# A change to a kernel

A Trainium2 kernel in raw Bass. Each change is traced through the code before it is run; then its result is given, and at the end why.

## The inputs

From the reference program:

~~~python
kernel_name = 'mk_gps_d1_gnn_r8_dc9ed9'
~~~

The reference program's inputs, by name, type and shape:

~~~text
x: float32 [6250, 256]
src: int32 [100000]
dst: int32 [100000]
L0_gnn_W: float32 [256, 256]
L0_gnn_b: float32 [256]
L0_mix_wq: float32 [256, 256]
L0_mix_bq: float32 [256]
L0_mix_wk: float32 [256, 256]
L0_mix_bk: float32 [256]
L0_mix_wv: float32 [256, 256]
L0_mix_bv: float32 [256]
L0_mix_wo: float32 [256, 256]
L0_mix_bo: float32 [256]
L0_ffn_gate_w: float32 [256, 8]
L0_ffn_gate_b: float32 [8]
L0_ffn_w1: float32 [8, 256, 1024]
L0_ffn_b1: float32 [8, 1024]
L0_ffn_w2: float32 [8, 1024, 256]
L0_ffn_b2: float32 [8, 256]
~~~

## The kernel

This version passes the check below. Parts that the changes do not touch are left out, as marked.

~~~python
from contextlib import ExitStack
import concourse.bass as bass
from concourse import mybir
F32 = mybir.dt.float32
F16 = mybir.dt.float16
I32 = mybir.dt.int32
ALU = mybir.AluOpType
ACT = mybir.ActivationFunctionType
AX = mybir.AxisListType.X
P = 128
D = 256
DK = D // P
# ... lines 13 to 17 left out
N = 6250
NT = -(-N // P)
# ... lines 20 to 34 left out
EBLK = -(-ECP // P)
# ... lines 36 to 40 left out
NX = 8
F = 1024
FC = F // P
# ... lines 44 to 49 stand in the diff
RB = 6
RING_X = -(-(RQ - FIRST) * G * D // DX) - 1
# ... lines 52 to 56 left out
T0 = 8
LEAD = 3
END = NT + BEHIND
J0 = END - T0
PLANNED = J0 + LEAD
JB = 4
FB = 4
PB = 8
GW = D + NX
BIG = 1.0e6
EPS = 1e-5
PAD_DST = 100000.0
MAGIC = 1.5 * 2.0 ** 23
# ... lines 70 to 76 stand in the diff
    w1_v = w1.rearrange("e (k p) f -> (e k) p f", p=P)
    with ExitStack() as ctx:
        def sb(name, shape, dt=F32):
            return ctx.enter_context(nc.sbuf_tensor(name, shape, dt))
# ... lines 81 to 99 left out
        iota_row = upper_of(P)
# ... lines 101 to 120 left out
        jrow = part_of(JB * ROW).rearrange("p (a d) -> p a d", a=JB)
# ... lines 122 to 126 left out
        fin = part_of(FB * D).rearrange("p (a d) -> p a d", a=FB)
        b2r = part_of(D)
# ... lines 129 to 147 left out
        gcon = sb("gcon", [P, 2, NX])
        xgs = sb("xgs", [P, NT, NX])
        std = sb("std", [P, NT])
        bqs = sb("bqs", [P, DK])
        gbs = sb("gbs", [P, NX])
# ... lines 153 to 157 left out
        expert_m8 = sb("expert_m8", [P, NX])
# ... lines 159 to 163 left out
        chunk_id = sb("chunk_id", [P, EBLK])
        chunk_i = sb("chunk_i", [P, EBLK], I32)
        lohi = sb("lohi", [NT, 2])
        new_col = sb("new_col", [NT, 1])
        spans = sb("spans", [1, 2, 64], I32)
        words = spans[0:1, 0, :]
# ... lines 170 to 176 stand in the diff
        sel_f = onehot[:, :, :, :].rearrange("p a b c -> p (a b c)").bitcast(F32)
        tile_iota = sb("tile_iota", [P, P])
        mv = sel_f[:, 0:2 * NT].rearrange("p (t a) -> p t a", a=2)
        rstd = sel_f[:, 2 * NT:3 * NT]
        iota_i = tile_iota[:, :].bitcast(I32)
# ... lines 182 to 184 left out
        rows_sb = sb("rows_sb", [P, RB, ROW])
        empty = rows_sb[:, 0, :]
        row_at = sb("row_at", [P, RB], I32)
        jtok = sb("jtok", [P, FB], I32)
        lg = sb("lg", [P, 5, NX])
# ... lines 190 to 204 stand in the diff
        pQ = bank("pQ")
        pH0 = bank("pH0")
        pH1 = bank("pH1")
        pY = bank("pY")
        pX = bank("pX")
        names = """w_in wg_ok w_late w_more w_big consts iota_ok ident_ok e_src e_dst e_padded e_f32 e_ps e_copied e_bound e_bt e_lohi
          e_rowps e_row e_newps e_new e_baseps spans_ok idx_ok x_pad zeroed tab_st rows_z ln_stats ln_std ln_rs ln_xn ln_xv
          xt_ps xt_sb ln_hi ln_dif ln_lo gw_wide gw_sb gc_in gc_ps gc_ok k_ps kb_ok ke_ok kk_ok kv_used gs_ok gt_ps gt_ok
# ... lines 213 to 219 stand in the diff
        x_in = [sem(f"x_in{i}") for i in range(BATCHES)]
        block = ctx.enter_context(nc.Block())
        class Chain:
            def __init__(self, eng, s, at=0):
                self.eng, self.s, self.n, self.at = eng, s, 0, at
            def __call__(self, ins):
                ins.then_inc(self.s, 1)
                self.n += 1
                self.eng.wait_ge(self.s, self.at + self.n)
            def mark(self, ins):
                ins.then_inc(self.s, 1)
                self.n += 1
            def wait(self):
                self.eng.wait_ge(self.s, self.at + self.n)
        def hold(eng, name):
            eng.sem_inc(S[name], 1)
# ... lines 236 to 241 left out
        def keys_ps(t):
            return (pT, pQ, pX, pY)[t % KB][:, 0:GW]
        def normed(eng, t):
            i, j = t // NB, t % NB
            if j < HALF_B:
                eng.wait_ge(S["ln_xn"], i * HALF_B + j + 1)
# ... lines 248 to 255 stand in the diff
                t0, n = i * NB, len(batch_tiles(i))
# ... lines 257 to 276 left out
            sp.dma_start(wks[:, :, D:GW], gate_w.rearrange("(k p) n -> p k n", p=P)).then_inc(S["w_late"], 16)
# ... lines 278 to 284 left out
            with nc.allow_non_contiguous_dma(reason="bias columns"):
# ... lines 286 to 288 left out
            sp.dma_start(bvs[0:1, :], bv.rearrange("(a n) -> a n", a=1)).then_inc(S["w_more"], 16)
# ... lines 290 to 296 stand in the diff
            sp.dma_start(xres, x_t[0, :, :]).then_inc(S["xr_in"], 16)
            def load_res(t, last=False):
                sp.wait_ge(S["tb_ok"], t)
                hold(sp, "sp_hold")
                if last:
                    sp.dma_start(xres[0:LAST, :], x[(NT - 1) * P:N, :]).then_inc(S["xr_in"], 16)
                else:
                    sp.dma_start(xres, x_t[bass.ds(t, 1), :, :].rearrange("t p d -> p (t d)")).then_inc(S["xr_in"], 16)
            def store_x1(t, last=False):
                sp.wait_ge(S["x1_ok"], t + 1)
                hold(sp, "sp_hold")
                if last:
                    sp.dma_start(out[(NT - 1) * P:N, :], rows_sb[0:LAST, t % RB, 0:D]).then_inc(S["row_st"], 16)
                else:
                    sp.dma_start(out_t[bass.ds(t, 1), :, :].rearrange("t p d -> p (t d)"),
                                 rows_sb[:, bass.ds(t % RB, 1), 0:D].rearrange("p a d -> p (a d)")).then_inc(S["row_st"], 16)
# ... lines 313 to 315 left out
            def load_rows(j, scattered, first=False):
                sp.wait_ge(S["plan_ok"], j + 1)
                hold(sp, "sp_hold")
                tile = load_plan(sp, j, 0)
                sp.wait_ge(S["scat_done"], scattered)
# ... lines 321 to 326 left out
                sp.dma_start(jrow[:, bass.ds(j % JB, 1), :].rearrange("p a d -> p (a d)"),
                             rows_t[bass.ds(tile, 1), :, :].rearrange("t p d -> p (t d)")).then_inc(S["j_in"], 16)
            def load_weights(j, first=False):
                e = load_plan(sp, j, 1)
                for h, (used, name) in enumerate((("h0_ps", "w1a_in"), ("h1_ps", "w1b_in"))):
# ... lines 332 to 334 left out
                    sp.dma_start(w1b[:, h, :, :], w1_v[bass.ds(e * DK, DK), :, h * 512:h * 512 + 512].rearrange("k p f -> p k f")).then_inc(S[name], 16)
            def load_bias(j, first=False):
                e = load_plan(sp, j, 1)
                if not first:
                    sp.wait_ge(S["y_sb"], j)
                    hold(sp, "sp_hold")
                sp.dma_start(b2r, b2[bass.ds(e, 1), :].broadcast_to([P, D])).then_inc(S["b2_in"], 16)
            def load_out(e):
                sp.dma_start(w2s[:, bass.ds(e * FC * D, FC * D)].rearrange("p (c d) -> p c d", c=FC),
                             w2[bass.ds(e, 1), :, :].rearrange("e (c p) d -> p (e c) d", p=P)).then_inc(S["w_big"], 16)
            def step(t, rows=True, weights=True, bias=True, big=False):
                if not isinstance(t, int) or 1 <= t <= NT:
                    store_x1(t - 1, isinstance(t, int) and t == NT)
                if rows:
                    load_rows(t - T0 + 2, t * 16 - 16, rows == "first")
                if not isinstance(t, int) or t + 1 < NT:
                    load_res(t + 1, isinstance(t, int) and t + 1 == NT - 1)
                if weights:
                    load_weights(t - T0 + 1, weights == "first")
                if bias:
                    load_bias(t - T0, bias == "first")
                if big:
                    load_out(t)
                if not isinstance(t, int) or 1 <= t <= NT:
                    stored(t - 1)
# ... lines 360 to 375 left out
            end = sp.value_load(last_job, min_val=J0, max_val=J0 + NX * JOBS)
# ... lines 377 to 379 left out
            sp.wait_ge(S["fin_sc"], end * 16 + 32)
# ... lines 381 to 383 left out
        def _(g):
            g.memset(edges[:, 0:ESTG].bitcast(I32), int(PAD_DST)).then_inc(S["e_padded"], 1)
            g.memset(edges[:, ESTG:2 * ESTG].bitcast(I32), 0).then_inc(S["e_padded"], 1)
            g.memset(xall[:, NT - 1, 0:D], 0.0).then_inc(S["x_pad"], 1)
            g.iota(iota_i, [[1, P]], base=0, channel_multiplier=0).then_inc(S["iota_ok"], 1)
            g.iota(chunk_i[:, :], [[P, EBLK]], base=0, channel_multiplier=1).then_inc(S["iota_ok"], 1)
            g.memset(ident[:, :], 0.0).then_inc(S["consts"], 1)
            g.memset(tri[:, :], 1.0).then_inc(S["consts"], 1)
# ... lines 392 to 412 stand in the diff
                    g.tensor_scalar(xall[:, t, 0:D], xall[:, t, 0:D], mv[:, t, 0:1], rstd[:, t:t + 1],
                                    ALU.subtract, ALU.mult).then_inc(S["ln_xn"], 1)
# ... lines 415 to 423 left out
            def finish(j):
                g.wait_ge(S["fin_sc"], j * 16 + 16)
                g.sem_inc(S["fin_free"], 1)
                g.wait_ge(S["fin_ok"], j + 1)
                hold(g, "pool_hold")
                def send(b):
                    g.indirect_dma_start(out[:, :], bass.IndirectOffsetOnAxis(ap=jtok[:, b:b + 1], axis=0),
                                         fin[:, b, :], None,
                                         bounds_check=N - 1, oob_is_err=False).then_inc(S["fin_sc"], 16)
                pick((g.snap(j % FB), 0), FB, send)
            def event(t, done_r):
                g.wait_ge(S["scat_done"], t * 16 + 16)
                g.sem_inc(S["row_free"], 1)
                g.wait_ge(S["row_ok"], t + 1)
# ... lines 438 to 444 stand in the diff
                    g.reg_add(done_r, done_r, 1)
                    g.sem_inc(S["pool_hold"], 1)
            def load_end(reg, t):
                g.load(reg, words[0:1, bass.ds(t, 1)])
                w = g.snap(reg)
                g.reg_mov(reg, w // PACK + w % PACK)
                g.reg_add(reg, reg, -1)
            def events(tile, tend, done_r, f):
                with g.While(lambda: g.snap(tend) < f - LAG):
# ... lines 454 to 460 left out
            def copy_idx(i, half):
                o = half * HALF
                g.tensor_copy(idx[:, o:o + HALF], src_t[:, bass.ds((i % TURNS) * IDX + o, HALF)]).then_inc(S["idx_ok"], 1)
            def gather(i, q, tile=None, tend=None, done_r=None):
# ... lines 465 to 474 left out
                for j in range(G):
                    g.indirect_dma_start(gathered[:, s * G + j, :], None, table[:, :],
                                         bass.IndirectOffsetOnAxis(ap=idx[:, q * G + j:q * G + j + 1], axis=0)).then_inc(landed[s], 16)
# ... lines 478 to 502 left out
            end = g.value_load(last_job, min_val=J0, max_val=J0 + NX * JOBS)
# ... lines 504 to 506 left out
        def _(a):
# ... lines 508 to 510 left out
            a.dma_start(w_last, gnn_w[DC:D, :].broadcast_to([P, D])).then_inc(S["w_in"], 16)
            a.dma_start(wos[:, :, 0:D], wo.rearrange("(k p) n -> p k n", p=P)).then_inc(S["w_in"], 16)
# ... lines 513 to 519 stand in the diff
                a.activation(std[:, t0:t0 + n], mv[:, t0:t0 + n, 1], ACT.Sqrt, bias=eps[:, 0:1]).then_inc(S["ln_std"], 1)
            def columns_out(t):
                a.wait_ge(S["xt_ps"], t + 1)
                a.activation(xts[:, t, :, :].rearrange("p k n -> p (k n)"), turned(t), ACT.Copy).then_inc(S["xt_sb"], 1)
            def high(t):
                normed(a, t)
                a.activation(tall[:, t, 0:DC], xall[:, t, 0:DC], ACT.Copy).then_inc(S["ln_hi"], 1)
            def low(t):
                a.wait_ge(S["ln_dif"], t + 1)
                a.activation(tall[:, t, D:D + DC], dif[:, t % NB, 0:DC], ACT.Copy, scale=LO).then_inc(S["ln_lo"], 1)
            std_(0)
            std_(1)
            for t in range(NT + 2):
# ... lines 533 to 540 left out
                if t == 3 * NB:
                    for w, b in enumerate((pH0, pH1)):
                        a.wait_ge(S["gw_wide"], w + 1)
                        a.activation(turned_w[:, w, :, :].rearrange("p k n -> p (k n)"), b[:, :], ACT.Copy).then_inc(S["gw_sb"], 1)
            def features(t, b):
                a.wait_ge(S["kb_ok"], t + 1)
                a.activation(kr[:, b, :], kb[:, b, :], ACT.Relu)
                a.activation(kb[:, b, :], kb[:, b, :], ACT.Exp).then_inc(S["ke_ok"], 1)
# ... lines 549 to 559 left out
            a.activation(ksr[0:1, :], pX[0:1, 0:D], ACT.Copy).then_inc(S["gt_ok"], 1)
            a.wait_ge(S["m_ps"], 1)
            for k in range(DK):
                a.activation(ms[:, k, :], (pQ, pT)[k][:, 0:GW], ACT.Copy).then_inc(S["ms_ok"], 1)
            def ready(t):
                a.wait_ge(S["rdeg_ok"], t + 1)
                a.sem_inc(S["act_hold"], 1)
                a.activation(ss, pA[:, 0:D], ACT.Copy, scale=rdeg[:, 0:1]).then_inc(S["ah_ok"], 1)
            def query(t, den=True):
                if isinstance(t, int) and t == 0:
                    a.wait_ge(S["qd_ps"], 1)
                else:
                    a.wait_ge(S["qf_ok"], t)
                    a.sem_inc(S["act_hold"], 1)
                    a.wait_ge(S["qd_ps"], t + 1)
                for out_, f in ((qr, ACT.Relu), (qe, ACT.Exp)):
                    for k in range(DK):
                        ins = a.activation(out_[:, k * P:(k + 1) * P], pQ[:, k * P:(k + 1) * P], f, bias=bqs[:, k:k + 1])
                ins.then_inc(S["qe_ok"], 1)
            def divisor(t):
                a.wait_ge(S["qd_ps"], t + 2)
                a.activation(qn, pQ[:, D:2 * D], ACT.Identity, bias=eps[:, 1:2]).then_inc(S["dn_ok"], 1)
            def deviation(t):
                a.wait_ge(S["st_ok"], t + 1)
# ... lines 584 to 596 stand in the diff
                a.activation(cols[:, lo:hi], pT[:, lo:hi], ACT.Copy).then_inc(S["t_sb"], 1)
            def hidden(j):
                e = load_plan(a, j, 1)
                for h, (name, ph) in enumerate((("h0_ps", pH0), ("h1_ps", pH1))):
                    a.wait_ge(S[name], j + 1)
                    for c in range(FC // 2):
# ... lines 603 to 609 stand in the diff
                if inner or t + 1 < NT:
                    query(t + 1)
                if inner or t < NT:
                    divisor(t)
                if turn:
# ... lines 615 to 631 stand in the diff
            a.wait_ge(S["tail_ok"], 1)
# ... lines 633 to 642 stand in the diff
            def turn_edges(a):
                pe.wait_ge(S["e_f32"], a + 1)
                for b in range(EBLK):
                    o = ((pT, pQ), (pX, pY))[a][b // 4][:, (b % 4) * P:(b % 4 + 1) * P]
                    ins = pe.transpose(o, edge_f(a)[:, b, :], ident[:, :])
                ins.then_inc(S["e_ps"], 1)
            def turn(t):
# ... lines 650 to 690 left out
            pe.matmul(pX[0:NT, 0:1], new_row[0:1, 0:NT], ident[0:1, 0:1], start=True, stop=True).then_inc(S["e_newps"], 1)
# ... lines 692 to 714 left out
            with pe.register("held") as at_r, pe.register("pair") as pair_r, pe.register("now") as now_r, pe.register("last") as last_r:
# ... lines 716 to 788 left out
                def expert(j):
                    e = load_plan(pe, j, 1)
                    if not isinstance(j, int) or j >= 1:
                        pe.wait_ge(S["y_sb"], j)
# ... lines 793 to 819 left out
                def step(t, turn=True, work=True, out_=True):
                    inner = not isinstance(t, int)
                    if inner or 1 <= t <= NT:
                        ins = project_sum(t - 1)
                    else:
                        pe.wait_ge(S["t_sb"], t)
                    if inner or 2 <= t:
                        ins = count(t - 2)
                    if inner or t >= 1:
                        ins.then_inc(S["px_ps"], 1)
                    if inner or t < NT:
                        pe.wait_ge(S["qf_ok"], t + 1)
                        pe.sem_inc(S["pe_hold"], 1)
                        if inner or t + 1 < NT:
                            query(t + 1)
                        divisor(t).then_inc(S["qd_ps"], 1)
                    if out_:
                        expert(t - T0 - 1)
                    if work:
                        hidden(t - T0)
                    if inner or t < NT:
                        ins = turn_sums(t)
                    if turn:
                        ins = turn_rows(t - T0 + 1)
                    ins.then_inc(S["t_ps"], 1)
                    if inner or t + 1 < NT:
                        sum_start(load_span(t + 1))
                        sum_rest()
# ... lines 848 to 908 left out
                end = pe.value_load(last_job, min_val=J0, max_val=J0 + NX * JOBS)
                expert(n + (J0 - 2))
                pe.wait_ge(S["t_sb"], end + (END - J0))
# ... lines 912 to 915 left out
        def _(v):
            c = Chain(v, S["dve_c"])
            v.wait_ge(S["iota_ok"], 2)
            c.mark(v.tensor_copy(iota_row[:, :], iota_i))
            c.mark(v.tensor_scalar(expert_m8[:, :], iota_i[:, 0:NX], float(-NX), None, ALU.add))
            c.mark(v.tensor_copy(chunk_id[:, :], chunk_i[:, :]))
            c.mark(v.memset(cnt16[:, :], 0.0))
            v.wait_ge(S["ident_ok"], 2)
# ... lines 924 to 932 stand in the diff
            def edge_limits():
# ... lines 934 to 942 stand in the diff
                b0, b1_ = ((pT, pQ), (pX, pY))[a]
# ... lines 944 to 949 left out
            def rest(t):
# ... lines 951 to 953 left out
                v.tensor_tensor(dif[:, t % NB, 0:DC], xall[:, t, 0:DC], tall[:, t, 0:DC], ALU.subtract).then_inc(S["ln_dif"], 1)
# ... lines 955 to 979 left out
            for i in range(BATCHES):
                t0, n = i * NB, len(batch_tiles(i))
                v.wait_ge(S["ln_std"], i + 1)
                v.reciprocal(rstd[:, t0:t0 + n], std[:, t0:t0 + n]).then_inc(S["ln_rs"], 1)
                v.wait_ge(S["ln_rs"], i + 1)
                for t in batch_tiles(i)[HALF_B:]:
                    v.tensor_scalar(xall[:, t, 0:D], xall[:, t, 0:D], mv[:, t, 0:1], rstd[:, t:t + 1],
                                    ALU.subtract, ALU.mult).then_inc(S["ln_xv"], 1)
# ... lines 988 to 1052 left out
            c(v.tensor_scalar(base_row[0:1, 0:NT], pT[0:1, 0:NT], float(EQ), None, ALU.mult))
            c.mark(v.tensor_tensor(new_row[0:1, 0:NT], lh_row[0:1, 1, 0:NT], lh_row[0:1, 0, 0:NT], ALU.subtract))
            c(v.tensor_tensor(lh_row[0:1, 0, 0:NT], lh_row[0:1, 0, 0:NT], base_row[0:1, 0:NT], ALU.add))
            c.mark(v.scalar_tensor_tensor(words[0:1, 0:NT], lh_row[0:1, 0, 0:NT], float(PACK), new_row[0:1, 0:NT], ALU.mult, ALU.add))
            c.mark(v.tensor_copy(ends[0:1, 0, :], lh_row[0:1, 0, 0:NT]))
            c.mark(v.tensor_tensor(ends[0:1, 2, :], lh_row[0:1, 0, 0:NT], new_row[0:1, 0:NT], ALU.add))
            c.mark(v.scalar_tensor_tensor(ends[0:1, 1, :], new_row[0:1, 0:NT], float(EARLY), lh_row[0:1, 0, 0:NT], ALU.min, ALU.add))
# ... lines 1060 to 1066 stand in the diff
                v.tensor_tensor(kb[:, b, :], keys_ps(t)[:, 0:D], bks, ALU.add).then_inc(S["kb_ok"], 1)
# ... lines 1068 to 1074 stand in the diff
                v.reg_mov(pair_r, 1)
                def one_hot(ch, wait=True):
                    n = v.snap(pair_r)
                    if wait:
                        v.wait_ge(S["oh_slots"], n)
                    v.tensor_tensor(onehot[:, n % OQ, :, :],
                                    tile_iota[:, :].rearrange("p (a n) -> p a n", a=1).broadcast_to([P, G, P]),
                                    dst_t[:, bass.ds(ch % EQ * G, G)].rearrange("p (g a) -> p g a", a=1).broadcast_to([P, G, P]),
                                    ALU.is_equal).then_inc(S["oh_ready"], 1)
# ... lines 1084 to 1089 left out
                def early():
                    one_hots(v.snap(first_r), v.snap(mid_r), wait=False)
                def some():
                    mid, end = v.snap(mid_r), v.snap(end_r)
                    with v.If(mid < end):
                        one_hot(mid)
                        v.reg_add(mid_r, mid_r, 1)
                        v.sem_inc(S["dve_hold"], 1)
                def late():
                    mid, end = v.snap(mid_r), v.snap(end_r)
                    with v.If(mid < end):
                        one_hots(mid, end)
                        v.sem_inc(S["dve_hold"], 1)
                def next_tile(t):
                    load_ends(t + 1)
                    v.wait_ge(S["oh_ready"], v.snap(pair_r))
                    v.sem_inc(S["dve_hold"], 1)
                    p = part("tile_c", t)
# ... lines 1108 to 1115 left out
                def shares(t):
# ... lines 1117 to 1123 left out
                    v.tensor_tensor(qn, qf, qn, ALU.mult).then_inc(S["qn_ok"], 1)
                def degrees(t):
# ... lines 1126 to 1131 left out
                    v.reciprocal(rdeg[:, :], deg[:, :]).then_inc(S["rdeg_ok"], 1)
                def combine(t):
                    v.wait_ge(S["ah_ok"], t + 1)
                    hold(v, "dve_hold")
                    v.scalar_tensor_tensor(ss, pA[:, D:2 * D], rdeg[:, 1:2], ss, ALU.mult, ALU.add).then_inc(S["s_ok"], 1)
# ... lines 1137 to 1140 left out
                def node_out(t):
                    k = part("x1_c", t)
                    v.wait_ge(S["tb_ok"], t + 1)
                    hold(v, "dve_hold")
                    v.wait_ge(S["row_stored"], t + 1)
                    hold(v, "dve_hold")
                    v.wait_ge(S["row_free"], t + 1)
                    hold(v, "dve_hold")
# ... lines 1149 to 1155 stand in the diff
                    assert k.n == K["x1_c"]
                    hold(v, "dve_hold")
                    v.bn_aggr(sc[:, 0:2], stats[:, 0, 0, :]).then_inc(S["st_ok"], 1)
                def route(t):
# ... lines 1160 to 1173 stand in the diff
                def place(t):
                    k = part("place_c", t)
                    v.wait_ge(S["oh_ok"], t + 1)
                    hold(v, "dve_hold")
                    v.wait_ge(S["ex_ok"], t + 1)
                    hold(v, "dve_hold")
                    k.mark(v.reciprocal(rows_sb[:, t % RB, C_PRB:C_PRB + 1], sc[:, 5:6]))
                    v.wait_ge(S["px_ps"], t + 2)
# ... lines 1182 to 1230 stand in the diff
                    v.sem_inc(S["j_free"], 1)
                def step(t, planned=True, job=True):
                    inner = not isinstance(t, int)
                    if inner or t < NT:
                        late()
                        degrees(t)
                    if inner or t + 1 < NT:
                        next_tile(t)
                    if inner or t < NT:
                        combine(t)
                    if inner or 1 <= t <= NT:
                        node_out(t - 1)
                    if inner or t >= 2:
                        place(t - 2)
                    if planned:
                        plan(t - T0 + LEAD, 1.0 if isinstance(t, int) and t == END - 1 else float(P))
                    if inner or t >= 1:
                        v.sem_inc(S["px_free"], 1)
                    if inner or t < NT:
                        shares(t)
                    if inner or t + 1 < NT:
                        queries(t + 1)
                    if inner or t < NT:
                        residual(t)
                    if inner or 1 <= t <= NT:
                        route(t - 1)
                    if job:
                        post(t - T0 - 1)
# ... lines 1259 to 1286 left out
                v.wait_ge(S["ms_ok"], 2)
# ... lines 1288 to 1293 stand in the diff
                v.sem_inc(S["j_free"], JB)
                queries(0)
                some()
                step(0, False, False)
                step(1, False, False)
                with v.Fori(2, T0 - LEAD) as t:
                    step(t, False, False)
                with v.Fori(T0 - LEAD, T0 + 1) as t:
                    step(t, True, False)
                with v.Fori(T0 + 1, NT - 1) as t:
                    step(t)
# ... lines 1305 to 1311 stand in the diff
                c(v.tensor_reduce(sc[0:1, 0:1], lg[0:1, 0, :], AX, ALU.add))
                c.mark(v.tensor_scalar(tail_n, sc[0:1, 0:1], float(LEAD), None, ALU.add))
                c(v.tensor_scalar(last_job, sc[0:1, 0:1], float(J0 + LEAD - 1), None, ALU.add))
                v.sem_inc(S["tail_ok"], 1)
                n = v.value_load(tail_n, min_val=LEAD, max_val=NX * JOBS)
                plan(PLANNED, 1.0)
                plan(PLANNED + 1, 1.0)
                with v.Fori(0, n) as i:
                    post(i + (J0 - 1))
                    plan(i + (PLANNED + 2), 1.0)
                end = v.value_load(last_job, min_val=J0, max_val=J0 + NX * JOBS)
# ... lines 1323 to 1344 left out
~~~

## The check

Each version is built for the chip and then run in the instruction-level simulator with its race detector on. The run must end, and the outputs must be finite and agree with the reference within bounds. A version can fail by a data race, a semaphore race, a deadlock, NaN or inf, wrong values, a read of memory that it has not written, or a refusal by the build. The simulator fills memory that was never written with NaN and refuses most reads of bytes that still belong to an earlier tile. The race detector takes semaphore waits and drains, with what follows from them, as order. Queue order serves between TensorE's matmuls and transposes, except in the row-tile case below; on another engine it does not order a compute instruction's write after an earlier compute instruction's read, whatever the distance. It also counts as data races, when nothing orders them, two engines on one PSUM bank and 32-partition quadrant, reads included; two matmuls from different row tiles of one tiling mode into one bank and quadrant; and two Pool instructions in which different Q7 cores both read or both write the same 16 partitions, the cores being counted from each operand's start partition. A wait on an engine's compute instruction covers its earlier compute instructions. Most reads of SBUF or PSUM bytes last written under another tensor's name are refused, padding included.

## Change 1, to the kernel above

~~~diff
--- before.py
+++ after.py
@@ -44,6 +44,8 @@
 CAP = 977
 SLOTS = 1024
 JOBS = SLOTS // P
+ES = 16
+ROWS = NX * ES * P
 LO = 2048.0
 ROW = D + 4
 C_RSTD, C_NMR, C_PRB, C_TOK = D, D + 1, D + 2, D + 3
@@ -70,7 +72,7 @@
 def gps_block(nc, x, src, dst, gnn_w, gnn_b, wq, bq, wk, bk, wv, bv, wo, bo,
               gate_w, gate_b, w1, b1, w2, b2, out):
     table = nc.dram_tensor("table", [NT * P, 2 * D], F16).ap()
-    rows = nc.dram_tensor("rows", [NX * SLOTS + P, ROW], F32).ap()
+    rows = nc.dram_tensor("rows", [ROWS, ROW], F32).ap()
     rows_t = rows.rearrange("(s p) d -> s p d", p=P)
     x_t = x[0:(NT - 1) * P, :].rearrange("(t p) d -> t p d", p=P)
     out_t = out[0:(NT - 1) * P, :].rearrange("(t p) d -> t p d", p=P)
@@ -170,7 +172,7 @@
         rounds = spans[0:1, 1, 0:1]
         last_job = spans[0:1, 1, 1:2]
         tail_n = spans[0:1, 1, 2:3]
-        planw = sb("planw", [1, PB * 2], I32)
+        planw = sb("planw", [1, PB], I32)
         ends = sb("ends", [1, 3, NT], I32)
         idx = sb("idx", [P, IDX], I32)
         onehot = sb("onehot", [P, OQ, G, P], F16)
@@ -190,15 +192,13 @@
         sc = sb("sc", [P, 12])
         oh16 = sb("oh16", [P, NX], F16)
         cnt16 = sb("cnt16", [P, NX], F16)
-        rn = sb("rn", [P, 2])
         sd = sb("sd", [P, 1])
-        tok = sb("tok", [P, 1])
-        wts = sb("wts", [1, NX + 1])
-        pend = sb("pend", [1, NX + 1])
-        psel = sb("psel", [1, NX + 1])
-        pst = sb("pst", [1, 3, NX + 1])
-        ptmp = sb("ptmp", [1, 2, NX + 1])
-        pout = sb("pout", [1, 4])
+        tok_i = sb("tok_i", [P, NT], I32)
+        neg_inf = sb("neg_inf", [P, 1])
+        first_row = sb("first_row", [1, NX])
+        next_tile_ = sb("next_tile_", [1, NX])
+        pend = sb("pend", [1, 2, NX])
+        pout = sb("pout", [1, 1])
         pA = bank("pA")
         pD = bank("pD")
         pT = bank("pT")
@@ -213,7 +213,7 @@
           kvt_ps kvt_ok m_ps ms_ok bo_in slots relayed oh_slots oh_ready agg_done rdeg_ok ah_ok s_ok xr_in tb_ok
           qd_ps qe_ok qf_ok dn_ok qn_ok px_ps px_free t_ps t_sb x1_ok st_ok sd_ok nmx_ok ex_ok oh_ok row_ok row_st
           row_stored row_free scat_done plan_ok tail_ok w1a_in w1b_in b2_in j_in j_free xj_ok h0_ps h1_ps h_sb y_ps y_sb
-          fin_ok fin_sc fin_free dve_c tile_c agg_c share_c x1_c route_c place_c plan_c post_c sp_hold act_hold dve_hold
+          fin_ok fin_sc fin_free dve_c tile_c agg_c share_c x1_c route_c place_c plan_c post_c b2_ok sp_hold act_hold dve_hold
           pool_hold pe_hold""".split()
         S = {n: sem(n) for n in names}
         landed = [sem(f"landed{j}") for j in range(RQ)]
@@ -248,8 +248,8 @@
             else:
                 eng.wait_ge(S["ln_xv"], i * HALF_B + j - HALF_B + 1)
         def load_plan(eng, j, k):
-            top = NX * SLOTS // P if k == 0 else NX - 1
-            return eng.value_load(planw[0:1, bass.ds(j % PB * 2 + k, 1)], min_val=0, max_val=top)
+            tile = eng.value_load(planw[0:1, bass.ds(j % PB, 1)], min_val=0, max_val=(NX - 1) * ES + JOBS)
+            return tile if k == 0 else eng.snap(tile // ES)
         @block.sync
         def _(sp):
             def load_x(i):
@@ -290,7 +290,7 @@
             sp.dma_start(gbs[:, :], gate_b.partition_broadcast(P)).then_inc(S["w_more"], 16)
             sp.wait_ge(S["rows_z"], 2)
             for i in range(1, NX):
-                sp.dma_start(rows_t[i * JOBS:(i + 1) * JOBS, :, :].rearrange("s p d -> p s d"),
+                sp.dma_start(rows_t[i * ES + 1:i * ES + 1 + JOBS, :, :].rearrange("s p d -> p s d"),
                              empty.rearrange("p (a d) -> p a d", a=1).broadcast_to([P, JOBS, ROW])).then_inc(S["zeroed"], 16)
             sp.wait_ge(S["ms_ok"], 2)
             sp.dma_start(bob, bo.partition_broadcast(P)).then_inc(S["bo_in"], 16)
@@ -392,21 +392,23 @@
             g.memset(c16[:, 1:4, :], 1.0).then_inc(S["consts"], 1)
             g.memset(zero16, 0.0).then_inc(S["consts"], 1)
             g.memset(eps[:, 0:1], EPS).then_inc(S["consts"], 1)
+            g.iota(tok_i[:, :], [[P, NT]], base=0, channel_multiplier=1).then_inc(S["consts"], 1)
+            g.memset(neg_inf[:, :].bitcast(I32), -(1 << 23)).then_inc(S["consts"], 1)
             g.memset(eps[:, 1:2], 1e-6).then_inc(S["consts"], 1)
             g.memset(xall[:, :, D:DX], 1.0).then_inc(S["consts"], 1)
             g.memset(tall[:, :, DC:D], 1.0).then_inc(S["consts"], 1)
             g.memset(tall[:, :, D + DC:2 * D], 0.0).then_inc(S["consts"], 1)
             g.memset(empty[:, 0:C_TOK], 0.0).then_inc(S["rows_z"], 1)
             g.memset(empty[:, C_TOK:ROW].bitcast(I32), N).then_inc(S["rows_z"], 1)
-            g.wait_ge(S["consts"], 9)
+            g.wait_ge(S["consts"], 11)
             g.affine_select(out=ident[:, :], in_=ident[:, :], compare_op=ALU.not_equal, fill=1.0, base=0,
                             pattern=[[-1, P]], channel_multiplier=1).then_inc(S["ident_ok"], 1)
             g.affine_select(out=tri[:, :], in_=tri[:, :], compare_op=ALU.is_ge, fill=0.0, base=0,
                             pattern=[[1, P]], channel_multiplier=-1).then_inc(S["ident_ok"], 1)
             g.wait_ge(S["rows_z"], 2)
-            g.dma_start(rows_t[0:JOBS, :, :].rearrange("s p d -> p s d"),
+            g.dma_start(rows_t[1:1 + JOBS, :, :].rearrange("s p d -> p s d"),
                         empty.rearrange("p (a d) -> p a d", a=1).broadcast_to([P, JOBS, ROW])).then_inc(S["scat_done"], 16)
-            g.dma_start(rows_t[NX * JOBS, :, :], empty).then_inc(S["fin_sc"], 16)
+            g.dma_start(rows_t[0, :, :], empty).then_inc(S["fin_sc"], 16)
             for i in range(BATCHES):
                 g.wait_ge(S["ln_rs"], i + 1)
                 for t in batch_tiles(i)[0:HALF_B]:
@@ -438,7 +440,7 @@
                 hold(g, "pool_hold")
                 def send(b):
                     g.indirect_dma_start(rows[:, :], bass.IndirectOffsetOnAxis(ap=row_at[:, b:b + 1], axis=0), rows_sb[:, b, :], None,
-                                         bounds_check=NX * SLOTS - 1, oob_is_err=False).then_inc(S["scat_done"], 16)
+                                         bounds_check=ROWS - 1, oob_is_err=False).then_inc(S["scat_done"], 16)
                 pick((g.snap(t % RB), 0), RB, send)
                 with g.If(T0 - 1 < t):
                     finish(g.snap(done_r))
@@ -513,7 +515,7 @@
             a.dma_start(gws[:, :, :], gate_w.rearrange("(k p) n -> p k n", p=P)).then_inc(S["w_in"], 16)
             with nc.allow_non_contiguous_dma(reason="bias columns"):
                 a.dma_start(gbias[:, :], bo.rearrange("(k p) -> p k", p=P)).then_inc(S["w_in"], 16)
-            a.wait_ge(S["consts"], 9)
+            a.wait_ge(S["consts"], 11)
             def std_(i):
                 t0, n = i * NB, len(batch_tiles(i))
                 a.wait_ge(S["ln_stats"], i + 1)
@@ -584,13 +586,18 @@
                 a.activation(sd[:, 0:1], sc[:, 1:2], ACT.Sqrt, bias=eps[:, 0:1]).then_inc(S["sd_ok"], 1)
             def softmax(t):
                 a.wait_ge(S["nmx_ok"], t + 1)
-                a.activation(lg[:, 1, :], lg[:, 0, :], ACT.Exp, bias=sc[:, 4:5], accum_out=sc[:, 5:6]).then_inc(S["ex_ok"], 1)
+                a.activation(rows_sb[:, t % RB, C_TOK:C_TOK + 1].bitcast(I32), tok_i[:, bass.ds(t, 1)], ACT.Copy)
+                a.activation(lg[:, 1, :], lg[:, 0, :], ACT.Exp, bias=sc[:, 4:5], scale=-1.0, accum_out=sc[:, 5:6]).then_inc(S["ex_ok"], 1)
             def job_rows(j):
                 a.wait_ge(S["j_in"], j * 16 + 16)
                 a.sem_inc(S["act_hold"], 1)
                 a.activation(xj, jrow[:, j % JB, 0:D], ACT.Identity,
                              scale=jrow[:, j % JB, C_RSTD:C_RSTD + 1],
                              bias=jrow[:, j % JB, C_NMR:C_NMR + 1]).then_inc(S["xj_ok"], 1)
+            def job_bias(j):
+                a.wait_ge(S["b2_in"], j * 16 + 16)
+                a.sem_inc(S["act_hold"], 1)
+                a.activation(b2r, b2r, ACT.Copy, scale=jrow[:, j % JB, C_PRB:C_PRB + 1]).then_inc(S["b2_ok"], 1)
             def columns(t, node, job):
                 a.wait_ge(S["t_ps"], t + 1)
                 lo, hi = 0 if node else D, 2 * D if job else D
@@ -603,7 +610,7 @@
                         ins = a.activation(hs[:, h * FC // 2 + c, :], ph[:, c * P:(c + 1) * P], ACT.Relu,
                                            bias=b1s[:, bass.ds(e * FC + h * FC // 2 + c, 1)])
                     ins.then_inc(S["h_sb"], 1)
-            def step(t, turn=True, work=True):
+            def step(t, turn=True, work=True, out_=True):
                 inner = not isinstance(t, int)
                 if inner or t < NT:
                     ready(t)
@@ -615,17 +622,20 @@
                     job_rows(t - T0 + 1)
                 if inner or 1 <= t <= NT:
                     deviation(t - 1)
+                if out_:
+                    job_bias(t - T0 - 1)
                 if work:
                     hidden(t - T0)
                 columns(t, inner or t < NT, turn)
                 if inner or 1 <= t <= NT:
                     softmax(t - 1)
             query(0)
-            step(0, False, False)
+            step(0, False, False, False)
             with a.Fori(1, T0 - 1) as t:
-                step(t, False, False)
-            step(T0 - 1, True, False)
-            with a.Fori(T0, NT - 1) as t:
+                step(t, False, False, False)
+            step(T0 - 1, True, False, False)
+            step(T0, True, True, False)
+            with a.Fori(T0 + 1, NT - 1) as t:
                 step(t)
             for t in range(NT - 1, END):
                 step(t)
@@ -633,10 +643,13 @@
             n = a.value_load(tail_n, min_val=LEAD, max_val=NX * JOBS)
             with a.Fori(0, n - 1) as i:
                 job_rows(i + (J0 + 1))
+                job_bias(i + (J0 - 1))
                 hidden(i + J0)
                 columns(i + END, False, True)
             end = a.value_load(last_job, min_val=J0, max_val=J0 + NX * JOBS)
+            job_bias(n + (J0 - 2))
             hidden(end)
+            job_bias(end)
         @block.tensor
         def _(pe):
             pe.wait_ge(S["ident_ok"], 2)
@@ -924,9 +937,6 @@
             c.mark(v.tensor_copy(tri16, tri[:, :]))
             c.mark(v.memset(ks[:, :, :], 0.0))
             c.mark(v.memset(spans[:, :, :], 1 << 30))
-            c.mark(v.memset(pend[:, :], float(P)))
-            c.mark(v.memset(pst[:, 0, :], 0.0))
-            c.mark(v.memset(pst[:, 2, NX:NX + 1], 0.0))
             def edge_values(a):
                 v.wait_ge(S[("e_dst", "e_src")[a]], 48)
                 v.tensor_copy(edge_f(a).rearrange("p b e -> p (b e)"), edge_f(a).bitcast(I32).rearrange("p b e -> p (b e)")).then_inc(S["e_f32"], 1)
@@ -934,9 +944,8 @@
                 v.wait_ge(S["e_f32"], 2)
                 c.mark(v.tensor_reduce(cmin[:, :], edge_f(0), AX, ALU.min))
                 c(v.tensor_reduce(cmax[:, :], edge_f(0), AX, ALU.max))
-                c.mark(v.tensor_scalar(wts[0:1, :], iota_row[0:1, 0:NX + 1], -1.0, float(NX + 1), ALU.mult, ALU.add))
-                c.mark(v.tensor_scalar(pst[0:1, 1, :], iota_row[0:1, 0:NX + 1], float(JOBS), None, ALU.mult))
-                c.mark(v.tensor_copy(pst[0:1, 2, 0:NX], iota_row[0:1, 0:NX]))
+                c.mark(v.tensor_scalar(first_row[0:1, :], iota_row[0:1, 0:NX], float(ES * P), float(P), ALU.mult, ALU.add))
+                c.mark(v.tensor_scalar(next_tile_[0:1, :], iota_row[0:1, 0:NX], float(ES), 1.0, ALU.mult, ALU.add))
             def edge_columns(a):
                 v.wait_ge(S["e_ps"], a + 1)
                 t = (dst_t, src_t)[a]
@@ -1060,7 +1069,7 @@
             c(v.tensor_scalar(rounds, base_row[0:1, NT - 1:NT], 1.0 / BODY, float(TURNS), ALU.mult, ALU.add))
             v.sem_inc(S["spans_ok"], 1)
             c.mark(v.tensor_copy(tile_iota[:, :], iota_row[:, :]))
-            c(v.tensor_copy(tok[:, :], chunk_id[:, 0:1]))
+            c(v.tensor_scalar(gcon[:, 0, :], gcon[:, 0, :], -1.0, None, ALU.mult))
             def keys(t, b):
                 v.wait_ge(S["k_ps"], t + 1)
                 c.mark(v.scalar_tensor_tensor(xgs[:, t, :], keys_ps(t)[:, D:GW], std[:, t:t + 1], xgs[:, t, :], ALU.mult, ALU.add))
@@ -1068,7 +1077,7 @@
             def features(t, b):
                 v.wait_ge(S["ke_ok"], t + 1)
                 v.scalar_tensor_tensor(kr[:, b, :], kb[:, b, :], 1.0, kr[:, b, :], ALU.min, ALU.add).then_inc(S["kk_ok"], 1)
-            K = {"agg_c": 2, "share_c": 1, "x1_c": 2, "route_c": 8, "place_c": 10, "tile_c": 1, "plan_c": 8, "post_c": 6}
+            K = {"agg_c": 2, "share_c": 1, "x1_c": 2, "route_c": 6, "place_c": 6, "tile_c": 1, "plan_c": 5, "post_c": 4}
             def part(name, t):
                 return Chain(v, S[name], t * K[name])
             with v.register("pair_v") as pair_r, v.register("first") as first_r, v.register("early_end") as mid_r, v.register("end") as end_r:
@@ -1149,7 +1158,7 @@
                     v.wait_ge(S["px_ps"], t + 1)
                     hold(v, "dve_hold")
                     v.tensor_tensor(rows_sb[:, t % RB, 0:D], pX[:, 0:D], tb, ALU.add).then_inc(S["x1_ok"], 1)
-                    k.mark(v.tensor_tensor(lg[:, 4, :], pX[:, D:GW], xgs[:, t, :], ALU.add))
+                    k.mark(v.scalar_tensor_tensor(lg[:, 4, :], pX[:, D:GW], -1.0, xgs[:, t, :], ALU.mult, ALU.subtract))
                     v.wait_ge(S["x1_ok"], t + 1)
                     hold(v, "dve_hold")
                     k(v.bn_stats(stats[:, 0, 0, :], rows_sb[:, t % RB, 0:D]))
@@ -1160,14 +1169,15 @@
                     k = part("route_c", t)
                     v.wait_ge(S["sd_ok"], t + 1)
                     hold(v, "dve_hold")
-                    k(v.reciprocal(rn[:, 0:1], sd[:, 0:1]))
-                    k(v.scalar_tensor_tensor(rn[:, 1:2], sc[:, 0:1], -1.0, rn[:, 0:1], ALU.mult, ALU.mult))
-                    k(v.scalar_tensor_tensor(lg[:, 2, :], gcon[:, 0, :], rn[:, 1:2], gbs[:, :], ALU.mult, ALU.add))
-                    k(v.scalar_tensor_tensor(lg[:, 0, :], lg[:, 4, :], rn[:, 0:1], lg[:, 2, :], ALU.mult, ALU.add))
-                    k.mark(v.tensor_copy(rows_sb[:, t % RB, C_RSTD:C_NMR + 1], rn[:, :]))
-                    k(v.tensor_reduce(sc[:, 3:4], lg[:, 0, :], AX, ALU.max))
-                    v.tensor_scalar(sc[:, 4:5], sc[:, 3:4], -1.0, None, ALU.mult).then_inc(S["nmx_ok"], 1)
-                    k(v.scalar_tensor_tensor(lg[:, 2, :], lg[:, 0, :], sc[:, 3:4], expert_m8[:, :], ALU.is_ge, ALU.mult))
+                    r_std, r_nmr = (rows_sb[:, t % RB, a:a + 1] for a in (C_RSTD, C_NMR))
+                    k(v.reciprocal(r_std, sd[:, 0:1]))
+                    k(v.scalar_tensor_tensor(r_nmr, sc[:, 0:1], -1.0, r_std, ALU.mult, ALU.mult))
+                    k(v.scalar_tensor_tensor(lg[:, 2, :], gcon[:, 0, :], r_nmr, gbs[:, :], ALU.mult, ALU.add))
+                    k(v.scalar_tensor_tensor(lg[:, 0, :], lg[:, 4, :], r_std, lg[:, 2, :], ALU.mult, ALU.add))
+                    v.tensor_reduce(sc[:, 4:5], lg[:, 0, :], AX, ALU.min).then_inc(S["nmx_ok"], 1)
+                    v.wait_ge(S["nmx_ok"], t + 1)
+                    hold(v, "dve_hold")
+                    k(v.scalar_tensor_tensor(lg[:, 2, :], lg[:, 0, :], sc[:, 4:5], expert_m8[:, :], ALU.is_le, ALU.mult))
                     k(v.tensor_reduce(sc[:, 6:7], lg[:, 2, :], AX, ALU.min))
                     v.tensor_scalar(oh16[:, :], expert_m8[:, :], sc[:, 6:7], None, ALU.is_equal).then_inc(S["oh_ok"], 1)
                     assert k.n == K["route_c"]
@@ -1182,49 +1192,39 @@
                     hold(v, "dve_hold")
                     k(v.tensor_tensor(lg[:, 3, :], pX[:, GW:GW + NX], oh16[:, :], ALU.mult))
                     k.mark(v.tensor_reduce(sc[:, 7:8], lg[:, 3, :], AX, ALU.add))
-                    k.mark(v.tensor_tensor(cnt16[:, :], cnt16[:, :], oh16[:, :], ALU.add))
-                    k(v.tensor_scalar(sc[:, 8:9], sc[:, 6:7], float(SLOTS), float(NX * SLOTS - 1), ALU.mult, ALU.add))
-                    k.mark(v.tensor_copy(rows_sb[:, t % RB, C_TOK:C_TOK + 1].bitcast(I32), tok[:, :]))
+                    k(v.tensor_tensor(cnt16[:, :], cnt16[:, :], oh16[:, :], ALU.add))
                     k.mark(v.tensor_scalar(sc[:, 9:10], sc[:, 7:8], float(CAP), BIG, ALU.is_gt, ALU.mult))
-                    k(v.tensor_tensor(sc[:, 8:9], sc[:, 8:9], sc[:, 7:8], ALU.add))
-                    k.mark(v.tensor_scalar(tok[:, :], tok[:, :], float(P), None, ALU.add))
-                    k(v.tensor_tensor(row_at[:, bass.ds(t % RB, 1)], sc[:, 8:9], sc[:, 9:10], ALU.add))
+                    k(v.scalar_tensor_tensor(sc[:, 8:9], sc[:, 6:7], float(ES * P), sc[:, 7:8], ALU.mult, ALU.add))
                     assert k.n == K["place_c"], k.n
-                    v.sem_inc(S["row_ok"], 1)
+                    v.scalar_tensor_tensor(row_at[:, bass.ds(t % RB, 1)], sc[:, 8:9], float(NX * ES * P + P - 1), sc[:, 9:10],
+                                           ALU.add, ALU.add).then_inc(S["row_ok"], 1)
                 def plan(j, least=float(P)):
                     k = part("plan_c", j)
-                    k(v.scalar_tensor_tensor(pend[0:1, 0:NX], pX[0:1, GW + NX:GW + 2 * NX], float(CAP), pst[0:1, 0, 0:NX], ALU.min, ALU.subtract))
-                    k(v.scalar_tensor_tensor(ptmp[0:1, 0, :], pend[0:1, :], least, wts[0:1, :], ALU.is_ge, ALU.mult))
-                    k(v.tensor_reduce(pout[0:1, 0:1], ptmp[0:1, 0, :], AX, ALU.max))
-                    k(v.tensor_scalar(psel[0:1, :], wts[0:1, :], pout[0:1, 0:1], None, ALU.is_equal))
-                    k(v.tensor_tensor(ptmp[0:1, :, :], pst[0:1, 1:3, :],
-                                      psel[0:1, :].rearrange("p (a n) -> p a n", a=1).broadcast_to([1, 2, NX + 1]), ALU.mult))
-                    k.mark(v.scalar_tensor_tensor(pst[0:1, 0, 0:NX], psel[0:1, 0:NX], float(P), pst[0:1, 0, 0:NX], ALU.mult, ALU.add))
-                    k(v.tensor_reduce(pout[0:1, 2:4], ptmp[0:1, :, :], AX, ALU.add))
-                    k(v.tensor_tensor(pst[0:1, 1, 0:NX], psel[0:1, 0:NX], pst[0:1, 1, 0:NX], ALU.add))
+                    k(v.scalar_tensor_tensor(pend[0:1, 0, :], pX[0:1, GW + NX:GW + 2 * NX], float(CAP), first_row[0:1, :], ALU.min, ALU.add))
+                    k(v.scalar_tensor_tensor(pend[0:1, 0, :], next_tile_[0:1, :], float(-P), pend[0:1, 0, :], ALU.mult, ALU.add))
+                    k(v.scalar_tensor_tensor(pend[0:1, 1, :], pend[0:1, 0, :], least, next_tile_[0:1, :], ALU.is_ge, ALU.mult))
+                    k(v.tensor_reduce(pout[0:1, 0:1], pend[0:1, 1, :], AX, ALU.max))
+                    k.mark(v.scalar_tensor_tensor(next_tile_[0:1, :], next_tile_[0:1, :], pout[0:1, 0:1], next_tile_[0:1, :], ALU.is_equal, ALU.add))
                     assert k.n == K["plan_c"], k.n
-                    v.tensor_copy(planw[0:1, bass.ds(j % PB * 2, 2)], pout[0:1, 2:4]).then_inc(S["plan_ok"], 1)
+                    v.tensor_copy(planw[0:1, bass.ds(j % PB, 1)], pout[0:1, 0:1]).then_inc(S["plan_ok"], 1)
                 def post(j):
                     k = part("post_c", j)
                     y1, mask, yc = y[:, 0, :], y[:, 1, :].bitcast(I32), y[:, 2, :]
-                    same = fin[:, j % FB, :]
                     v.wait_ge(S["y_ps"], j + 1)
                     v.sem_inc(S["dve_hold"], 1)
-                    v.wait_ge(S["b2_in"], j * 16 + 16)
+                    v.wait_ge(S["b2_ok"], j + 1)
                     v.sem_inc(S["dve_hold"], 1)
-                    v.tensor_tensor(y1, pY[:, 0:D], b2r, ALU.add).then_inc(S["y_sb"], 1)
+                    v.scalar_tensor_tensor(y1, pY[:, 0:D], jrow[:, j % JB, C_PRB:C_PRB + 1], b2r, ALU.mult, ALU.add).then_inc(S["y_sb"], 1)
                     v.wait_ge(S["y_sb"], j + 1)
                     v.sem_inc(S["dve_hold"], 1)
-                    k(v.tensor_scalar(y1, y1, jrow[:, j % JB, C_PRB:C_PRB + 1], None, ALU.mult))
+                    k.mark(v.tensor_scalar(mask, y1, 0.0, 0.0, ALU.mult, ALU.is_equal))
+                    k(v.tensor_scalar(yc, y1, 1.0e4, -1.0e4, ALU.min, ALU.max))
+                    k(v.scalar_tensor_tensor(yc, y1, neg_inf[:, 0:1], yc, ALU.is_ge, ALU.mult))
+                    hold(v, "dve_hold")
+                    k(v.copy_predicated(yc, mask, y1))
+                    assert k.n == K["post_c"], k.n
                     v.wait_ge(S["fin_free"], j + 1)
                     v.sem_inc(S["dve_hold"], 1)
-                    k.mark(v.tensor_scalar(mask, y1, 0.0, 0.0, ALU.mult, ALU.is_equal))
-                    k.mark(v.tensor_scalar(yc, y1, 1.0e4, -1.0e4, ALU.min, ALU.max))
-                    k(v.tensor_tensor(same, y1, y1, ALU.is_equal))
-                    k(v.tensor_tensor(yc, yc, same, ALU.mult))
-                    hold(v, "dve_hold")
-                    k(v.copy_predicated(yc, mask, y1))
-                    assert k.n == K["post_c"], k.n
                     v.tensor_copy(jtok[:, bass.ds(j % FB, 1)], jrow[:, j % JB, C_TOK:C_TOK + 1].bitcast(I32))
                     v.tensor_tensor(fin[:, j % FB, :], yc, jrow[:, j % JB, 0:D], ALU.add).then_inc(S["fin_ok"], 1)
                     v.wait_ge(S["fin_ok"], j + 1)
@@ -1288,6 +1288,7 @@
                 v.wait_ge(S["zeroed"], 16 * (NX - 1))
                 v.wait_ge(S["scat_done"], 16)
                 v.wait_ge(S["bo_in"], 16)
+                c(v.tensor_scalar(gbs[:, :], gbs[:, :], -1.0, None, ALU.mult))
                 v.sem_inc(S["row_stored"], RB)
                 v.sem_inc(S["row_free"], RB - 1)
                 v.sem_inc(S["fin_free"], FB - 1)
@@ -1305,7 +1306,9 @@
                 for t in range(NT - 1, END):
                     step(t)
                 c.wait()
-                c(v.scalar_tensor_tensor(lg[0:1, 0, :], pX[0:1, GW + NX:GW + 2 * NX], float(CAP), pst[0:1, 0, 0:NX], ALU.min, ALU.subtract))
+                v.wait_ge(S["plan_c"], PLANNED * K["plan_c"])
+                c(v.scalar_tensor_tensor(lg[0:1, 0, :], pX[0:1, GW + NX:GW + 2 * NX], float(CAP), first_row[0:1, :], ALU.min, ALU.add))
+                c(v.scalar_tensor_tensor(lg[0:1, 0, :], next_tile_[0:1, :], float(-P), lg[0:1, 0, :], ALU.mult, ALU.add))
                 c(v.tensor_scalar(lg[0:1, 0, :], lg[0:1, 0, :], 1.0 / P, (P - 1) / (2.0 * P), ALU.mult, ALU.add))
                 c(v.tensor_scalar(lg[0:1, 0, :], lg[0:1, 0, :], MAGIC, None, ALU.add))
                 c(v.tensor_scalar(lg[0:1, 0, :], lg[0:1, 0, :], -MAGIC, None, ALU.add))
~~~

### Trace

1. Hunks in order.
- ES=16 and ROWS=16384. `rows` grows; `planw` is halved.
- `rn`, `tok`, `wts`, `psel`, `pst` and `ptmp` go. `tok_i`, `neg_inf`, `first_row` and `next_tile_` come; `pend` and `pout` are reshaped.
- Semaphore `b2_ok` is added. `load_plan` derives the expert from the tile.
- Zeroing DMAs move to start at tile 16e+1. Pool adds an iota and a memset, with `consts` 9→11. The scatter bound becomes ROWS-1.
- ACT copies the token, uses `scale=-1.0` in the softmax, and gains `job_bias` in the steps and tail.
- DVE negates `gcon[:,0]`, `lg[:,4]` and `gbs`. `route`, `place`, `plan`, `post` and the tail sums are rewritten, with new K counts.

2. Constants. The `consts` increments are ident, tri, c16, zero16, eps0, eps1, xall and tall twice: 9. With iota and neg_inf they make 11, the value that ACT and Pool wait for. DVE waits for `ident_ok` 2, issued after Pool's `wait_ge(S["consts"], 11)`, so `neg_inf` is complete for it. The int32 value -(1<<23) is 0xFF800000, which is -inf, and is exact in fp32. `tok_i[p,t]` = 128t+p, at most 6271, also exact through ACT's fp32.

3. Row layout. Expert e owns tiles 16e+1 to 16e+8. Zeroing covers these: Pool for e=0, SP for e=1..7. Tile 0 is the null tile, filled under `fin_sc`. In `place`, sc6=e-8, so sc8=(e-8)·2048+rank. Adding 16384+127 gives 2048e+128+(rank-1). For e=7 and rank 977 this is 15440, below 16384. Overflow adds 1e6 and is dropped. Tiles 9 to 15 of each block stay unwritten; can a plan name one? CAP 977 gives at most 8 jobs, offsets 0 to 7, so none is read.

4. Plan. `first_row`=2048e+128 and `next_tile_`=16e+1, so the first pending value is the capped count. With 130 rows for e=2: pending 130≥128 selects tile 33, and `is_equal` raises it to 34. The next pending value is 2, not eligible unless least is 1. With none eligible the maximum is 0, no entry equals 0, and the null tile is planned. tile//16 gives 2 for 33 and 7 for the highest, 120; `max_val` is 112+8=120. The highest expert now goes first, but each job carries its own tokens. Chain count is 4 waited plus 1 marked =5. The marked update of `next_tile_` is covered in the next plan by the wait on its first operation, before the second reads it. `planw` copies `pout` after the reduce was waited for, and later waits precede the next write of `pout`.

5. Tail sum. The last plan in the steps has j=J0+2, so plan_c reaches (J0+3)·5=PLANNED·5, the value waited for. Remainders 0, 1, 128 and -127 give 0.496, 1/128+0.496=0.504, 1.496 and -0.496, which round to 0, 1, 1 and 0. Good.

6. Route signs. `lg[:,4]` = -pX-xgs; `gcon[:,0]` and `gbs` are negated, so `lg[:,0]` is minus the logits. The minimum is minus the maximum logit. Exp gets -lg+sc4 = logit-max. `is_le` with a minimum over -8..-1 picks the first best expert. Waited operations number 4+2=6, matching K. Could `xgs` be initialised from `gcon` after its negation? That initialisation is in omitted lines and is not guessed. An in-place write after an earlier DVE read is covered by the preceding `c(...rounds...)` wait. The wait for the DMA into `gbs` is also omitted.

7. The statistics go straight into rows_sb slots. Node_out(t) waits for `row_stored` and `row_free` before touching the slot, and route(t) follows. The x1 store reads only 0:D. Each of r_std and r_nmr is waited for before its reader. Dynamic `[P,1]` scalars already existed with jrow.

8. Token on ACT. Does this write meet an older scatter? Softmax(t) waits for `nmx_ok` t+1, from DVE after node_out(t)'s waits, so slot t%6 is free. Does the new scatter see it? Exp's `ex_ok` covers the earlier ACT copy, place(t) waits for it, and `row_ok` now comes with the final DVE instruction, whose completion covers x1, statistics and probability. Tokens run t=0..48, within `tok_i`.

9. Place. Chained: reciprocal, product, reduce, cnt16, sc9, sc8 =6, matching K. The wait after cnt16 covers sc7; the wait after sc8 covers sc9. The final row_at instruction is unwaited on DVE, but reads no pX, and later plan or route waits cover its reads before sc8 is rewritten. `px_free` follows the waited pX reads and the waited cnt16 write.

10. Bias data. `load_bias(j)` waits for `y_sb` j, so DVE has read the old b2r. ACT waits for b2_in 16j+16 and scales in place; DVE waits for `b2_ok` j+1. jrow for j was waited for in job_rows(j), two steps earlier for j=0 (t=7 against 9). Slot release `j_free` comes at the end of post(j), after b2_ok. The result pY·p+b2·p equals the old (pY+b2)·p.

11. Can `job_bias` deadlock ACT? Job 0: SP step 8 loads bias 0 after x1_ok 8, plan_ok 3, scat_done 112, j_free 3, xj_ok 2, tb_ok 9 and h_ps 1. Those come from step 8 or earlier of ACT, DVE, Pool and PE. ACT asks at step 9. For t=20, job_bias(11) needs SP step 19 and y_sb 11, from DVE step 19's post(10), which needs b2_ok 11 from ACT step 19. ACT has just passed deviation(19), which needs DVE step 20, so post(10) is past. SP's load_weights(12) needs PE hidden(11), in PE step 19. No edge returns to ACT step 20.

12. Bias indices at the end. Steps cover 0 to J0-2. The loop covers J0-1 to J0+n-3. The two final calls are J0+n-2 and end=J0+n-1. All are contiguous. Job_bias(end) comes after hidden(end), and bias end needs only y_sb end, whose expert uses hidden(end-1). SP's tail lines are omitted, but the first tail bias J0-1 is loaded in step END-1.

13. Post. Waited order is mask marked, clamp, comparison product, predicated copy =4, matching K. jtok and fin are still written after `fin_free`; moving yc ahead touches only y, whose previous reader was waited for by fin_ok. A NaN compares false, ±inf compare true, so `>= -inf` replaces `y1==y1`. Does reading -inf count as inf on the way? The Trainium skill does not say; the operand was written as int32 and every result is finite for finite y1.

14. Build rules. Each two-input operation with pX or pY has one PSUM tensor, as the Trainium skill's PSUM page requires ("PSUM — Partial Sum Buffer"). `load_plan` adds one snap per expert load, and division on registers appears already in `w // PACK`. SBUF changes by at most a few hundred bytes per partition.

15. Weighing. No failure follows from the printed lines. The riskiest new access is ACT's in-place write of `b2r`, closed by `v.wait_ge(S["b2_ok"], j + 1)` and the `y_sb` wait in `load_bias`. Remaining doubt lies in omitted uses of `gcon` and the -inf operand. The forecast is that the version should pass.

Verdict before the run: it passes the check (chance of passing: 79 in 100).

### Result

The version produced NaN or inf.

~~~text
NonfiniteError: neg_inf has 128 nonfinite elements, 100%
~~~

## Trying a fix

The message says that all 128 elements of `neg_inf` are nonfinite. The tensor is [P, 1] with P = 128, and `g.memset(neg_inf[:, :].bitcast(I32), -(1 << 23))` stores 0xFF800000 in each partition. Read as fp32 by the comparison in `post`, that is -inf. Step 13 raised this point and dismissed it: finite results do not make the operand finite. One repair is a NaN test without a nonfinite operand that still keeps -inf clamped to -1.0e4. Any finite threshold under `is_ge` would turn -inf into 0. Comparing `y1` with itself separates the cases. Its result needs a place, and the `fin` slot serves once `fin_free` has been waited for, so that wait moves up. The constant goes, so `consts` reaches 10, and `post_c` counts 5.

~~~diff
--- before.py
+++ after.py
@@ -195,5 +195,4 @@
         sd = sb("sd", [P, 1])
         tok_i = sb("tok_i", [P, NT], I32)
-        neg_inf = sb("neg_inf", [P, 1])
         first_row = sb("first_row", [1, NX])
         next_tile_ = sb("next_tile_", [1, NX])
@@ -394,5 +393,4 @@
             g.memset(eps[:, 0:1], EPS).then_inc(S["consts"], 1)
             g.iota(tok_i[:, :], [[P, NT]], base=0, channel_multiplier=1).then_inc(S["consts"], 1)
-            g.memset(neg_inf[:, :].bitcast(I32), -(1 << 23)).then_inc(S["consts"], 1)
             g.memset(eps[:, 1:2], 1e-6).then_inc(S["consts"], 1)
             g.memset(xall[:, :, D:DX], 1.0).then_inc(S["consts"], 1)
@@ -401,5 +399,5 @@
             g.memset(empty[:, 0:C_TOK], 0.0).then_inc(S["rows_z"], 1)
             g.memset(empty[:, C_TOK:ROW].bitcast(I32), N).then_inc(S["rows_z"], 1)
-            g.wait_ge(S["consts"], 11)
+            g.wait_ge(S["consts"], 10)
             g.affine_select(out=ident[:, :], in_=ident[:, :], compare_op=ALU.not_equal, fill=1.0, base=0,
                             pattern=[[-1, P]], channel_multiplier=1).then_inc(S["ident_ok"], 1)
@@ -516,5 +514,5 @@
             with nc.allow_non_contiguous_dma(reason="bias columns"):
                 a.dma_start(gbias[:, :], bo.rearrange("(k p) -> p k", p=P)).then_inc(S["w_in"], 16)
-            a.wait_ge(S["consts"], 11)
+            a.wait_ge(S["consts"], 10)
             def std_(i):
                 t0, n = i * NB, len(batch_tiles(i))
@@ -1078,5 +1076,5 @@
                 v.wait_ge(S["ke_ok"], t + 1)
                 v.scalar_tensor_tensor(kr[:, b, :], kb[:, b, :], 1.0, kr[:, b, :], ALU.min, ALU.add).then_inc(S["kk_ok"], 1)
-            K = {"agg_c": 2, "share_c": 1, "x1_c": 2, "route_c": 6, "place_c": 6, "tile_c": 1, "plan_c": 5, "post_c": 4}
+            K = {"agg_c": 2, "share_c": 1, "x1_c": 2, "route_c": 6, "place_c": 6, "tile_c": 1, "plan_c": 5, "post_c": 5}
             def part(name, t):
                 return Chain(v, S[name], t * K[name])
@@ -1218,12 +1216,14 @@
                     v.wait_ge(S["y_sb"], j + 1)
                     v.sem_inc(S["dve_hold"], 1)
+                    same = fin[:, j % FB, :]
+                    v.wait_ge(S["fin_free"], j + 1)
+                    v.sem_inc(S["dve_hold"], 1)
                     k.mark(v.tensor_scalar(mask, y1, 0.0, 0.0, ALU.mult, ALU.is_equal))
-                    k(v.tensor_scalar(yc, y1, 1.0e4, -1.0e4, ALU.min, ALU.max))
-                    k(v.scalar_tensor_tensor(yc, y1, neg_inf[:, 0:1], yc, ALU.is_ge, ALU.mult))
+                    k.mark(v.tensor_scalar(yc, y1, 1.0e4, -1.0e4, ALU.min, ALU.max))
+                    k(v.tensor_tensor(same, y1, y1, ALU.is_equal))
+                    k(v.tensor_tensor(yc, yc, same, ALU.mult))
                     hold(v, "dve_hold")
                     k(v.copy_predicated(yc, mask, y1))
                     assert k.n == K["post_c"], k.n
-                    v.wait_ge(S["fin_free"], j + 1)
-                    v.sem_inc(S["dve_hold"], 1)
                     v.tensor_copy(jtok[:, bass.ds(j % FB, 1)], jrow[:, j % JB, C_TOK:C_TOK + 1].bitcast(I32))
                     v.tensor_tensor(fin[:, j % FB, :], yc, jrow[:, j % JB, 0:D], ALU.add).then_inc(S["fin_ok"], 1)
~~~

No operand is nonfinite by construction any more. The wait after `same` covers the marked clamp before the product reads `yc`, and the product is waited for before `fin` is overwritten. Two marks and three waited operations give 5; nine old constants plus `tok_i` give 10. The space total shrinks. The remaining risk is a fault hidden by the first one, in left-out lines that use `gcon` or `gbs`, or a race in the later jobs. Chance of passing: 83 in 100.

The patched version passed the check.

The run confirms that the patched version passes with no infinite operand left, not how it behaves on a chip. The patch cures the fault that the check reports, since the constant itself is gone; the printed code shows no harm from it on a chip. It gives up the fused comparison of the change: `post` has one instruction more, and its mask and clamp now come behind the `fin_free` wait instead of ahead of it. The rest of the change stays.

## Why change 1 failed

The deciding rule comes from the message and from the listed failure "NaN or inf": the message names an operand tensor, so an infinite operand read as floating-point fails in most instructions, as in this Vector comparison, even if no result is infinite. Before the change, `v.tensor_tensor(same, y1, y1, ALU.is_equal)` compared `y1` with itself and needed no constant.

On a chip the code shows no harm for finite `y1`. `mask` comes from `y1` alone, and `copy_predicated(yc, mask, y1)` replaces `yc` whatever the comparison gave. This is not run.

The trace in hindsight. Step 13 went wrong where it closed its own question with "the operand was written as int32 and every result is finite for finite y1". The integer view covers the write only, and the listed failure is not limited to results.

Step 2 had already worked out that the pattern is -inf, but looked only at whether the integer was exact and whether its write was complete. Set beside the check's "NaN or inf", that was reason to weigh the operand as a possible fault before the run. Step 15 was wrong to say that no failure follows from the printed lines: the memset and its fp32 read are both printed. It still listed the operand as a doubt but ranked ACT's in-place write of `b2r` as the riskier access.

The recounts in steps 2, 3, 5, 6, 9 and 13 of the `consts` total, the row limit, the tail remainders and the chain counts hold.

To carry over. When a change builds an infinity or NaN as a bit pattern through an integer view, find every floating-point read of those bytes; under a check that rejects nonfinite values on the way, such an operand fails in most instructions, as in this Vector comparison, even where all results are finite.
